# A change to a kernel

A Trainium2 kernel in raw Bass. Each change is traced through the code before it is run; then its result is given, and at the end why.

## The inputs

From the reference program:

~~~python
kernel_name = 'mk_cond_resid_d4_seqx_r8_958dd9'
~~~

The reference program's inputs, by name, type and shape:

~~~text
x: float32 [128, 32, 256]
itok_B_1_198: int32 [128]
itok_Bx257_0_4111: int32 [128, 257]
itok_B_37_3939: int32 [128]
itok_B_0_6: int32 [128]
itok_B_0_7: int32 [128]
fside_8xS_0: float32 [8, 32]
L0_cond_weights: float32 [200, 32, 32]
L1_cond_Wq: float32 [256, 256]
L1_cond_Wk: float32 [128, 256]
L1_cond_Wv: float32 [128, 256]
L1_cond_Wo: float32 [256, 256]
L1_cond_q_norm_scale: float32 [32]
L1_cond_k_norm_scale: float32 [32]
L1_cond_k_blocks: float32 [4112, 4, 16, 32]
L1_cond_v_blocks: float32 [4112, 4, 16, 32]
L2_cond_W: float32 [256, 256]
L2_cond_A: float32 [8, 16, 256]
L2_cond_Bm: float32 [8, 256, 16]
L2_cond_scalings: float32 [8]
L3_cond_weights: float32 [8, 32, 32]
~~~

## The kernel

This version passes the check below. Parts that the changes do not touch are left out, as marked.

~~~python
import numpy as np
import concourse.bass as bass
from concourse import mybir
from contextlib import ExitStack
F32 = mybir.dt.float32
I32 = mybir.dt.int32
ALU = mybir.AluOpType
ACT = mybir.ActivationFunctionType
AX = mybir.AxisListType
P = 128
B, T, D = 128, 32, 256
ROWS = B * T
BPT = P // T
TILES = ROWS // P
G, GSZ, HD = 4, 2, 32
# ... lines 16 to 18 left out
BLK = 16
# ... lines 20 to 27 left out
WS = 3
NW = B * WS
RS = 11
RSP = 12
KEYS = RS * BLK
KC = KEYS // 2
PH = 4
# ... lines 35 to 40 left out
RANK = 16
NAD = P // RANK
# ... lines 43 to 56 left out
def build(nc, a):
    ctx = ExitStack()
    with ctx:
        def sb(name, shape, dt=F32):
            return ctx.enter_context(nc.sbuf_tensor(name, shape, dt))
        def sem(name):
            return ctx.enter_context(nc.semaphore(name))
# ... lines 64 to 73 left out
        writer_keys = dram("writer_keys", [NW])
        block_rows = dram("block_rows", [NW * BLK, 2 * KV])
        block_rows_by_b = block_rows.rearrange("(b j o) e -> j b (o e)", j=WS, o=BLK)
# ... lines 77 to 81 left out
        k_slots = dram("k_slots", [2, B * RSP], I32)
        v_slots = dram("v_slots", [2, B * G * RSP], I32)
        ident = sb("ident", [P, P])
# ... lines 85 to 103 left out
        slot_idx = sb("slot_idx", [P, PH, 2 * 3 + 2 * RSP], I32)
        slot_now = sb("slot_now", [P, 2 * 3 + 2 * RSP], I32)
# ... lines 106 to 108 left out
        w_idx = sb("w_idx", [P, WS], I32)
        idx_cols = sb("idx_cols", [P, 4], I32)
        arena = sb("arena", [P, 25600])
        rows_all = arena[:, 0:12288].rearrange("p (j e) -> p j e", j=WS)
        rows_kv = arena[:, 0:12288].rearrange("p (j o n e) -> p j n o e", j=WS, o=BLK, n=2)
        blk_k = arena[:, 12288:18432].rearrange("p (j e) -> p j e", j=WS)
        blk_v = arena[:, 18432:24576].rearrange("p (j e) -> p j e", j=WS)
        k_raw = arena[:, 0:6144].rearrange("p (u g o d) -> p u g o d", u=3, g=G, o=BLK)
        v_raw = arena[:, 6144:11776]
# ... lines 118 to 132 stand in the diff
        hot_w = small[:, 544:544 + NBLK]
        iota_row = small[:, 816:816 + NBLK]
        wkey_bc = small[:, 1088:1088 + NW]
        order_bc = small[:, 1472:1472 + NW]
        scrap = small[:, 1856:1856 + NW]
        m_bc = small[:, 2240:2240 + B]
        tmp_bc = small[:, 2368:2368 + B]
        read_blk = small[:, 2496:2496 + RSP]
        read_w = small[:, 2512:2512 + RSP]
        wblk = small[:, 2528:2528 + WS]
        wkey = small[:, 2532:2532 + WS]
        own_w = small[:, 2540:2540 + WS]
        limits = small[:, 2544:2553].rearrange("p (n j) -> p n j", j=WS)
# ... lines 146 to 157 left out
        same_key = small[:, 2880:2880 + NW]
        later_key = small[:, 544:544 + NW]
        table_i = sb("table_i", [P, NBLK], I32)
        kv_bc_i = sb("kv_bc_i", [P, 2, B], I32)
        r_int = sb("r_int", [P, 2 * RSP + 2 * G * RSP], I32)
# ... lines 163 to 166 left out
        PAIRS = TILES // 2
# ... lines 168 to 177 left out
        qt = [cut(at, 512).rearrange("p (h r) -> p h r", h=GSZ) for at in (6656, 7168, 1024, 4096)]
# ... lines 179 to 201 left out
        q_bd = [q_area[:, 1024 * s:1024 * s + 1024].rearrange("p (b g n) -> p b g n", b=BPT, g=G) for s in range(2)]
        oT_ph = small[:, 0:GSZ * PROWS].rearrange("p (h r) -> p h r", h=GSZ)
        low = small[:, GSZ * PROWS:GSZ * PROWS + 512]
        bank = [ctx.enter_context(nc.psum_tensor(f"bank{i}", [P, 512], F32)) for i in range(8)]
        names = """weights_in qkv_in const_in table_in kv_in idx_in w0_gath w3_gath w0_eye w3_eye w0_out w3_out w0_in w3_in b3_in
            w0_clear w3_clear row_const tab_const pool_const ident_ready pool_step held wtr_done wtr_moved w_eye dve_pre
            angles_ready act_pre dve_tab keys_out keys_back xt_in0 xt_in1 xt_in2 xt_in3 l0_done x1_ready x1_out0 x1_out1
# ... lines 209 to 215 stand in the diff
            o_moved y_done y_moved lo_done lo_moved x3_done x3_moved l3_done l3_moved out_done0 out_done1""".split()
        S = {n: sem(n) for n in names}
        block = ctx.enter_context(nc.Block())
        def rounds(do, last):
            for r in range(last):
                do(r, r % 4, lambda lo, hi=99: lo <= r < hi)
# ... lines 222 to 228 left out
        wtr = []
        for c in range(2):
            for oc in range(2):
                wtr.append((wq_n[:, oc, c * P:c * P + P],
                            wqkv[:, c, 0:D].rearrange("p (h g d) -> p g h d", h=GSZ, g=G)[:, 2 * oc:2 * oc + 2], True))
            wtr.append((wk_n[:, c * P:c * P + P], wqkv[:, c, D:D + KV], False))
            wtr.append((wv_n[:, c * P:c * P + P], wqkv[:, c, D + KV:D + 2 * KV], False))
        for oc in range(2):
            for h in range(GSZ):
                wtr.append((wo_p[:, oc, h, :],
                            woT[:, h, oc * P:oc * P + P], False))
            for c in range(2):
                wtr.append((w_n[:, oc, c * P:c * P + P], wT[:, c, oc * P:oc * P + P], False))
            wtr.append((a_n[:, oc * P:oc * P + P], aT[:, oc, :], False))
# ... lines 243 to 249 stand in the diff
                             (kv_col[:, 0:1], a["itok_B_37_3939"].rearrange("(b o) -> b o", o=1))):
                sp.dma_start(dst, src).then_inc(S["table_in"], 16)
            lens = a["itok_B_37_3939"].rearrange("(o b) -> o b", o=1)
            sp.dma_start(kv_bc_i[:, 0, :], lens.broadcast_to([P, B])).then_inc(S["kv_in"], 16)
# ... lines 254 to 259 stand in the diff
                        sp.wait_ge(S["l0_done"], r - 3)
                    sp.dma_start(xt[s4], x_rows[PAIR * r:PAIR * r + PAIR, :].rearrange("(i p) d -> p i d", p=P)
                                 ).then_inc(S[f"xt_in{s4}"], 16)
                if on(3, PAIRS + 3):
                    here = r - 3
# ... lines 265 to 271 stand in the diff
                                     (bm_n[:, 0], a["L2_cond_Bm"].rearrange("n (c p) r -> c p n r", p=P)[0]),
                                     (bm_n[:, 1], a["L2_cond_Bm"].rearrange("n (c p) r -> c p n r", p=P)[1])):
                        sp.dma_start(dst, src).then_inc(S["weights_in"], 16)
            rounds(a1, PAIRS + 3)
            for s in range(2):
                sp.wait_ge(S[f"x1_out{s}"], 16 * (PAIRS // 2))
            def a2(r, s4, on):
                if on(0, PAIRS):
                    if on(4):
                        sp.wait_ge(S["q_done"], r - 3)
                    elif on(2):
                        sp.wait_ge(S["kv_done"], PAIRS)
                    sp.dma_start(x1q[s4], x1_T.rearrange("c p r -> p c r")[:, :, PAIR * r:PAIR * r + PAIR]
                                 ).then_inc(S[f"x1_in{s4}"], 16)
# ... lines 286 to 297 stand in the diff
                for j in range(BPT):
                    sp.dma_start(w3_bd[T * j:T * j + T, :, T * j:T * j + T],
                                 w3_by_b.rearrange("(i j) (t d) -> j t i d", j=BPT, d=T)[j][:, bass.ds(ph * 8, 8), :]
                                 ).then_inc(S["w3_in"], 16)
            def store(ph, i):
                sp.wait_ge(S["l3_moved"], 8 * ph + i + 1)
                sp.dma_start(out_rows[bass.ds(ph * PROWS + i * P, P), :], o_t[i % 2]).then_inc(S[f"out_done{i % 2}"], 16)
            def load_q(ph, half):
                sp.dma_start(qT_ph[:, :, half * UROWS:(half + 1) * UROWS],
                             q_T.rearrange("h p r -> p h r")[:, :, bass.ds(ph * PROWS + half * UROWS, UROWS)]).then_inc(S[f"q_in{half}"], 16)
            def load_x1(ph, half):
                sp.dma_start(xT_ph[:, :, half * UROWS:(half + 1) * UROWS],
                             x1_T.rearrange("c p r -> p c r")[:, :, bass.ds(ph * PROWS + half * UROWS, UROWS)]
                             ).then_inc(S[f"x1_unit{half}"], 16)
            def phase(ph, later, more):
                if later:
                    sp.wait_ge(S["x3_done"], 8 * ph - 4)
                load_x1(ph, 0)
                if later:
                    for i in range(4, 8):
                        store(ph - 1, i)
                    sp.wait_ge(S["x3_done"], 8 * ph)
                load_x1(ph, 1)
                if later:
                    sp.wait_ge(S["l3_done"], 8 * ph)
                else:
                    sp.wait_ge(S["w3_clear"], 1)
                load_w3(ph)
                if more:
                    sp.wait_ge(S["qbd_ready"], 8 * ph + 4)
# ... lines 328 to 330 left out
                if more:
                    sp.wait_ge(S["qbd_ready"], 8 * ph + 8)
# ... lines 333 to 339 left out
            for s in range(2):
                sp.wait_ge(S[f"out_done{s}"], 16 * PH * 4)
        @block.gpsimd
        def _(pool):
# ... lines 344 to 362 left out
            link(g.memset(ident[:, :], 0.0))
            link(g.affine_select(out=ident[:, :], in_=ident[:, :], compare_op=ALU.not_equal, fill=1.0, base=0,
                                 pattern=[[-1, P]], channel_multiplier=1))
            g.engine_nop().then_inc(S["ident_ready"], 1)
            g.iota(order_bc, pattern=[[1, WS], [WS, B]], base=1, channel_multiplier=0,
                   allow_small_or_imprecise_dtypes=True).then_inc(S["row_const"], 1)
            g.iota(own_w, pattern=[[1, WS]], base=1, channel_multiplier=WS,
                   allow_small_or_imprecise_dtypes=True).then_inc(S["row_const"], 1)
# ... lines 371 to 377 stand in the diff
            g.indirect_dma_start(gathered[:, 1, :], None, a["L3_cond_weights"].rearrange("s c d -> s (c d)"),
                                 bass.IndirectOffsetOnAxis(ap=idx_cols[:, 1:2], axis=0),
                                 bounds_check=7, oob_is_err=False).then_inc(S["w3_gath"], 16)
# ... lines 381 to 392 stand in the diff
                g.tensor_tensor(w_n[:, oc, oc * P:oc * P + P], w_n[:, oc, oc * P:oc * P + P], ident[:, :], op=ALU.add
                                ).then_inc(S["w_eye"], 1)
                for h in range(GSZ):
                    g.tensor_copy(wo_p[:, oc, h, :].rearrange("p (g d) -> p g d", g=G),
                                  wo_n[:, oc, :].rearrange("p (g h d) -> p g h d", g=G, h=GSZ)[:, :, h, :]).then_inc(S["w_eye"], 1)
            pool.wait_ge(S["w3_gath"], 32)
            for j in range(BPT):
                m = mask_wide[T * j:T * j + T, :]
                link(g.memset(m, 0.0))
                link(g.affine_select(out=m, in_=m, compare_op=ALU.is_ge, fill=NEG, base=OFFS,
                                     pattern=[[-1, KEYS + OFFS]], channel_multiplier=1))
# ... lines 404 to 410 stand in the diff
                for i in range(2):
                    g.indirect_dma_start(block_rows, bass.IndirectOffsetOnAxis(ap=row_idx[:, 2 * r + i:2 * r + i + 1], axis=0),
                                         kv_o[r][:, i, :], None, bounds_check=NW * BLK - 1, oob_is_err=False
                                         ).then_inc(S["rows_out"], 16)
                if r == 0:
                    link(g.memset(head_scale[:, :], SCALE))
                    link(g.affine_select(out=head_scale[:, :], in_=head_scale[:, :], compare_op=ALU.is_ge, fill=0.0, base=0,
                                         pattern=[[-T, BPT]], channel_multiplier=1))
                    link(g.affine_select(out=head_scale[:, :], in_=head_scale[:, :], compare_op=ALU.is_ge, fill=0.0, base=T - 1,
# ... lines 420 to 428 stand in the diff
                              rows_kv[:, j, 1, :, :].rearrange("p o (g d) -> p g o d", g=G)).then_inc(S["v_spread"], 1)
                pool.wait_ge(S["v_spread"], j + 1)
                pool.dma_start(merged_v.rearrange("(b j) e -> j b e", j=WS)[j], blk_v[:, j, :]).then_inc(S["merged_v_out"], 16)
            pool.wait_ge(S["slots_back"], 64)
            pool.wait_ge(S["k_spread"], WS)
            def gather(n, i):
                done = ("orig_in", "merged_in")[n]
                if i < 3:
                    g.indirect_dma_start(k_raw[:, i].rearrange("p g o d -> p (g o d)"), None, (k_by_block, merged_k)[n],
                                         bass.IndirectOffsetOnAxis(ap=slot_now[:, 3 * n + i:3 * n + i + 1], axis=0),
                                         bounds_check=(CACHE, NW)[n] - 1, oob_is_err=False).then_inc(S[done], 16)
                else:
                    r = i - 3
                    c = 6 + RSP * n + r
                    g.indirect_dma_start(v_raw[:, ROW_G * r:ROW_G * (r + 1)], None, (v_by_head, merged_v_by_head)[n],
                                         bass.IndirectOffsetOnAxis(ap=slot_now[:, c:c + 1], axis=0),
                                         bounds_check=(CACHE, NW)[n] * G - 1, oob_is_err=False).then_inc(S[done], 16)
            NG = 3 + RS
            g.tensor_copy(slot_now[:, :], slot_idx[:, 0, :]).then_inc(S["slots_now"], 1)
# ... lines 448 to 451 left out
            pool.wait_ge(S["merged_k_out"], 16 * WS)
            pool.wait_ge(S["merged_v_out"], 16 * WS)
            for i in range(NG):
                gather(1, i)
            pool.wait_ge(S["qtr_done"], PAIRS)
            def phase(ph, later, more):
                for b in range(PB + 1):
                    if b < PB:
# ... lines 460 to 464 left out
                        g.tensor_tensor(masks[b % 8], mask_wide[:, bass.ds(at, KEYS)],
                                        cols[:, 15:16].broadcast_to([P, KEYS]), op=ALU.add).then_inc(S["mask_ready"], 1)
# ... lines 467 to 487 left out
        def _(pe):
# ... lines 489 to 491 left out
            for n in range(NQKV):
                if n >= 4:
                    pe.wait_ge(S["wtr_moved"], n - 3)
                nc.tensor.transpose(bank[n % 4][:, 0:P], wtr[n][0], ident[:, :]).then_inc(S["wtr_done"], 1)
            pe.wait_ge(S["wtr_moved"], NQKV)
            pe.wait_ge(S["w0_in"], 16 * 2 * BPT)
            def a1(r, s4, on):
                s = s4 % 2
                if on(0, PAIRS):
                    if on(2):
                        pe.wait_ge(S["x1_ready"], r - 1)
                    pe.wait_ge(S[f"xt_in{s4}"], 16 + 4 * (r - s4))
                    for i in range(2):
                        for c in range(2):
                            last = mm(bank[s][:, c * PAIR + i * P:c * PAIR + i * P + P], xt[s4][:, i, c * P:c * P + P],
                                      w0_bd[r // 8][:, (2 * r + i) % 16, :], start=True, stop=True)
                    last.then_inc(S["l0_done"], 1)
                if on(1, PAIRS + 1):
                    pe.wait_ge(S["x1_ready"], r)
# ... lines 511 to 513 left out
                    for i in range(2):
                        for c in range(2):
                            last = mm(bank[2 + (r - 1) % 4][:, i * 256:i * 256 + 256], x1t[1 - s][:, c, i * P:i * P + P],
                                      wqkv[:, c, D:2 * D], start=c == 0, stop=c == 1)
                    last.then_inc(S["kv_done"], 1)
# ... lines 519 to 532 stand in the diff
                    pe.wait_ge(S[f"x1_in{s4}"], 16 + 4 * (r - s4))
                    if on(4):
                        pe.wait_ge(S["dve_q"], 5 * (r - 4) + 2)
                    else:
                        pe.wait_ge(S["dve_a"], 5 * (PAIRS - 4 + r) + 2)
                        pe.wait_ge(S["v_copied"], PAIRS - 3 + r)
                    for i in range(2):
                        for c in range(2):
                            last = mm(bank[2 + s4][:, i * 256:i * 256 + 256], x1q[s4][:, c, i * P:i * P + P],
                                      wqkv[:, c, 0:D], start=c == 0, stop=c == 1)
                    last.then_inc(S["q_done"], 1)
                if on(2, PAIRS + 2):
                    pe.wait_ge(S["q_ready"], r - 1)
# ... lines 546 to 552 stand in the diff
                                                       q_o[s][:, i, h * P:h * P + P], ident[:, :])
                    last.then_inc(S["qtr_done"], 1)
            rounds(a2, PAIRS + 2)
            def finish(w, piece, first):
# ... lines 557 to 559 left out
                if what == "y":
# ... lines 561 to 565 left out
                    for h in range(GSZ):
                        last = mm(bank[5 + q][:, :], woT[:, h, q * P:q * P + P], oT_ph[:, h, r0:r0 + UROWS],
                                  start=h == 0, stop=h == GSZ - 1)
                    last.then_inc(S["y_done"], 1)
                elif what == "lo":
                    pe.wait_ge(S["y_moved"], 2 * unit + 2)
                    for c in range(2):
                        last = mm(bank[5][:, :], aT[:, c, :], xT_ph[:, c, r0:r0 + UROWS], start=c == 0, stop=c == 1)
                    last.then_inc(S["lo_done"], 1)
                elif what == "x3":
# ... lines 576 to 581 left out
                    mm(bank[6][:, 0:D], low[:, q * P:q * P + P], bT[:, :], start=False, stop=True).then_inc(S["x3_done"], 1)
                else:
                    pe.wait_ge(S["x3_moved"], 4 * unit + q + 1)
                    pe.wait_ge(S["w3_in"], 16 * BPT * turn)
                    if q or not first:
                        pe.wait_ge(S["l3_moved"], 4 * unit + q)
                    mm(bank[7][:, 0:D], w3_bd[:, 4 * half + q, :], x3[q % 2], start=True, stop=True).then_inc(S["l3_done"], 1)
# ... lines 589 to 599 left out
            def phase(ph, later, more):
# ... lines 601 to 603 left out
                for step in range(STEPS):
                    b = step
                    if b < PB:
                        if b % BPT == 0:
                            pe.wait_ge(S["qbd_ready"], 8 * ph + b // BPT + 1)
# ... lines 609 to 666 left out
        def _(dve):
# ... lines 668 to 693 left out
            v.tensor_scalar(wkey[:, 2:3], wkey[:, 2:3], -1.0, None, ALU.add).then_inc(S["dve_tab"], 1)
# ... lines 695 to 720 left out
            dve.wait_ge(S["keys_back"], 16)
# ... lines 722 to 740 left out
            dve.wait_ge(S["key_step"], 4 * WS + 1)
# ... lines 742 to 773 left out
            def rotate_heads(heads, table, at, chain):
                v.tensor_tensor(by_head(rot_c, heads), by_head(nrm, heads),
                                table[:, 0, at, :][:, :, None, :].broadcast_to([P, 2, heads, HD]), op=ALU.mult).then_inc(S[chain], 1)
# ... lines 777 to 781 left out
            def a1(r, s4, on):
                s = s4 % 2
                if on(1, PAIRS + 1):
                    dve.wait_ge(S["sq_done"], r)
                    v.reduce_sum(ssum[1 - s][:, 0:2 * G], sq[1 - s][:, 0:2 * KV].rearrange("p (h d) -> p h d", d=HD), axis=AX.X
                                 ).then_inc(S["ms_done"], 1)
                if on(2, PAIRS + 2):
# ... lines 789 to 792 left out
                    v.reciprocal(rstd[s][:, 0:2 * G], rtmp[s][:, 0:2 * G]).then_inc(S["dve_a"], 1)
                if r == 2:
                    dve.wait_ge(S["idx_turned"], 1)
                    for j in range(BPT):
                        v.tensor_copy(row_idx[T * j:T * j + T, :], bank[7][0:T, j:B:BPT]).then_inc(S["idx_ready"], 1)
# ... lines 798 to 800 left out
                if on(2, PAIRS + 2):
                    dve.wait_ge(S["dve_a"], base + 1)
                    ps = bank[2 + (s4 - 2) % 4][:, :].rearrange("p (i h d) -> p i h d", i=2, d=HD)
                    scale_heads(ps[:, :, 0:G, :], G, rstd[s][:, 0:2 * G], "dve_a")
                    dve.wait_ge(S["dve_a"], base + 2)
                    rotate_heads(G, tables, slice(2 * r - 4, 2 * r - 2), "dve_a")
                if on(6):
                    match_step(r - 6)
# ... lines 809 to 815 stand in the diff
            link(v.tensor_scalar(idx_cols[:, 3:4], kv_col[:, 1:2], 4, None, ALU.logical_shift_right))
            link(v.tensor_copy(cols[:, 2:3], idx_cols[:, 3:4]))
            link(v.tensor_scalar(adapt[:, :], n_idx_bc[:, :], cols[:, 2:3], cols[:, 0:1], ALU.is_equal, ALU.mult))
# ... lines 819 to 822 left out
            for n, t in enumerate((r_a, r_b)):
                link(v.tensor_copy(r_int[:, RSP * n:RSP * n + RSP].rearrange("p (q u) -> p q u", u=3),
                                   t.rearrange("p (u q) -> p q u", u=3)))
                for g in range(G):
                    link(v.tensor_scalar(r_int[:, 24 + 48 * n + RSP * g:24 + 48 * n + RSP * g + RSP], t, float(G), float(g),
                                         ALU.mult, ALU.add))
            v.engine_nop().then_inc(S["dve_tab"], 1)
            def a2(r, s4, on):
                s = s4 % 2
                if on(1, PAIRS + 1):
                    dve.wait_ge(S["qsq_done"], r)
                    v.reduce_sum(ssum[1 - s][:, 0:2 * H], sq[1 - s].rearrange("p (h d) -> p h d", d=HD), axis=AX.X
                                 ).then_inc(S["qms_done"], 1)
                if on(2, PAIRS + 2):
                    base = 5 * (r - 2)
                    dve.wait_ge(S["qsqrt_done"], r - 1)
                    if on(3):
                        dve.wait_ge(S["q_ready"], r - 2)
                    else:
                        dve.wait_ge(S["rows_ready"], PAIRS)
                    v.reciprocal(rstd[s], rtmp[s]).then_inc(S["dve_q"], 1)
                    dve.wait_ge(S["dve_q"], base + 1)
                    ps = bank[2 + (s4 - 2) % 4][:, :].rearrange("p (i h d) -> p i h d", i=2, d=HD)
                    scale_heads(ps, H, rstd[s], "dve_q")
                    dve.wait_ge(S["dve_q"], base + 2)
                    rotate_heads(H, q_tables, slice(2 * r - 4, 2 * r - 2), "dve_q")
                    dve.wait_ge(S["dve_q"], base + 5)
                    if on(4):
                        dve.wait_ge(S["qtr_done"], r - 3)
                    v.tensor_tensor(q_o[s].rearrange("p i n -> p (i n)"), rot_c, rot_s, op=ALU.add).then_inc(S["q_ready"], 1)
# ... lines 853 to 879 left out
            def move_keys(ph, u, later):
# ... lines 881 to 883 left out
                for o4 in (1, 3):
                    n = 4 * u + o4
                    dve.wait_ge(S["ktr_done"], 12 * ph + n + 1)
                    v.tensor_copy(
                        kT[:, :, u * 64:u * 64 + 16 * q].rearrange("p b (r o) -> p b r o", o=BLK)[:, :, :, 4 * o4:4 * o4 + 4],
                        bank[n % 2][:, :].rearrange("p (o b r) -> p b r o", o=4, r=4)[:, :, 0:q, :]).then_inc(S["ktr_moved1"], 1)
            def expand(ph, q4):
                if q4 % 4 == 0:
                    dve.wait_ge(S[f"q_in{q4 // 4}"], 16 * (ph + 1))
                if q4 >= 2:
                    dve.wait_ge(S["s_done"], ph * PB + BPT * (q4 - 1))
# ... lines 895 to 900 left out
            def phase(ph, later, more):
                for step in range(STEPS + 1):
# ... lines 903 to 939 left out
                    if b >= 0 and b % 8 == 7:
# ... lines 941 to 944 left out
                        v.tensor_copy(oT_ph[:, :, 256 * i8:256 * i8 + 256].rearrange("p h (b t) -> p b h t", b=8),
                                      bank[4][:, :].rearrange("p (b h t) -> p b h t", b=8, h=GSZ)).then_inc(S["o_moved"], 1)
# ... lines 947 to 967 left out
        def _(act):
            s_ = nc.scalar
            for n, name in enumerate(("itok_B_1_198", "itok_B_0_7")):
                act.dma_start(idx_cols[:, n:n + 1], a[name].rearrange("(b o) -> b o", o=1)).then_inc(S["idx_in"], 16)
            ones = lambda n: a[n].rearrange("(o d) -> o d", o=1)
            act.dma_start(gain[:, 0, :], ones("L1_cond_q_norm_scale").broadcast_to([P, HD])).then_inc(S["const_in"], 16)
            act.dma_start(gain[:, 1, :], ones("L1_cond_k_norm_scale").broadcast_to([P, HD])).then_inc(S["const_in"], 16)
            act.dma_start(n_idx_bc[:, :], ones("itok_B_0_6").broadcast_to([P, B])).then_inc(S["const_in"], 16)
            act.dma_start(cols[:, 0:1], a["L2_cond_scalings"].rearrange("(n o) -> n o", o=1)[:, None, :].broadcast_to([NAD, RANK, 1])
                          ).then_inc(S["const_in"], 16)
            act.wait_ge(S["w0_gath"], 16)
# ... lines 979 to 994 stand in the diff
            for half in range(2):
                s_.activation(tables[:, 0, :, 16 * half:16 * half + 16], turn_c, ACT.Sin).then_inc(S["act_pre"], 1)
# ... lines 997 to 1003 stand in the diff
                    s_.activation(dst, src, ACT.Copy).then_inc(S["wtr_moved"], 1)
            for n in range(NQKV):
                move_weight(n)
            act.wait_ge(S["w3_gath"], 32)
            s_.activation(gathered[:, 1, 0::T + 1], gathered[:, 1, 0::T + 1], ACT.Identity, bias=1.0).then_inc(S["w3_eye"], 1)
            act.wait_ge(S["w3_eye"], 1)
            act.dma_start(w3_by_b, gathered[:, 1, :]).then_inc(S["w3_out"], 16)
            act.dma_start(b3_by_b, gathered_b).then_inc(S["w3_out"], 16)
            def a1(r, s4, on):
                s = s4 % 2
# ... lines 1014 to 1020 stand in the diff
                        act.wait_ge(S["dve_a"], 5 * (r - 4) + 1)
                    s_.activation(rtmp[s][:, 0:2 * G], ssum[s][:, 0:2 * G], ACT.Sqrt, scale=1.0 / HD, bias=eps_t[:, 0:1]
                                  ).then_inc(S["sqrt_done"], 1)
                if on(0, PAIRS):
# ... lines 1025 to 1028 left out
                    elif on(0, 1):
                        act.wait_ge(S["w3_out"], 32)
                    s_.activation(x1t[s].rearrange("p c r -> p (c r)"), bank[s][:, :], ACT.Copy).then_inc(S["x1_ready"], 1)
                if on(1, PAIRS + 1):
                    act.wait_ge(S["kv_done"], r)
                    if on(3):
                        act.wait_ge(S["ms_done"], r - 2)
# ... lines 1036 to 1057 stand in the diff
                              rows_kv[:, j, 0, :, :].rearrange("p o (g d) -> p g o d", g=G), ACT.Copy).then_inc(S["k_spread"], 1)
                act.wait_ge(S["k_spread"], j + 1)
# ... lines 1060 to 1069 stand in the diff
                    act.wait_ge(S["qms_done"], r - 1)
                    if on(4):
                        act.wait_ge(S["dve_q"], 5 * (r - 4) + 1)
                    else:
                        act.wait_ge(S["dve_a"], 5 * PAIRS)
                    s_.activation(rtmp[s], ssum[s], ACT.Sqrt, scale=1.0 / HD, bias=eps_t[:, 0:1]).then_inc(S["qsqrt_done"], 1)
                if on(0, PAIRS):
                    act.wait_ge(S["q_done"], r + 1)
                    if on(2):
                        act.wait_ge(S["qms_done"], r - 1)
# ... lines 1080 to 1092 stand in the diff
                what, q = piece
                if what == "x3":
                    act.wait_ge(S["x3_done"], 4 * unit + q + 1)
                    if q > 1 or not first:
                        act.wait_ge(S["l3_done"], 4 * unit + q - 1)
                    s_.activation(x3[q % 2], bank[6][:, 0:D], ACT.Copy).then_inc(S["x3_moved"], 1)
                elif what == "l3":
# ... lines 1100 to 1102 left out
                    s_.activation(o_t[q % 2], bank[7][:, 0:D], ACT.Identity, bias=b3_all[:, bass.ds(q0 + q, 1)]
                                  ).then_inc(S["l3_moved"], 1)
            def sort_keys(ph, u, later):
# ... lines 1106 to 1111 left out
                s_.activation(k_perm[u % 2][1].rearrange("p o (g d) -> p o g d", g=G),
                     k_raw[:, u, :, 8:16, :].rearrange("p g o d -> p o g d"), ACT.Copy).then_inc(S["k_sorted0"], 1)
            def move_keys(ph, u, later):
# ... lines 1115 to 1117 left out
                for o4 in (0, 2):
                    n = 4 * u + o4
                    act.wait_ge(S["ktr_done"], 12 * ph + n + 1)
                    s_.activation(
                        kT[:, :, u * 64:u * 64 + 16 * q].rearrange("p b (r o) -> p b r o", o=BLK)[:, :, :, 4 * o4:4 * o4 + 4],
                        bank[n % 2][:, :].rearrange("p (o b r) -> p b r o", o=4, r=4)[:, :, 0:q, :], ACT.Copy).then_inc(S["ktr_moved0"], 1)
            def phase(ph, later, more):
                for step in range(STEPS + 1):
# ... lines 1126 to 1129 left out
                    if step < len(VTR):
                        for n in range(sum(VTR[:step]), sum(VTR[:step + 1])):
                            if n % 2 == 0:
# ... lines 1133 to 1136 left out
                                s_.activation(vK[0:KC, c, 4 * d4:4 * d4 + 4, :].rearrange("p d n -> p (d n)"), bank[2 + n % 3][0:KC, :],
                                              ACT.Copy).then_inc(S["vtr_moved0"], 1)
# ... lines 1139 to 1148 left out
                    if 0 <= b < PB:
# ... lines 1150 to 1154 left out
                        s_.activation(pT[b % 2][0:KC, :], bank[2 + b % 2][0:KC, :], ACT.Copy).then_inc(S["pt_moved"], 1)
# ... lines 1156 to 1187 left out
~~~

## The check

Each version is built for the chip and then run in the instruction-level simulator with its race detector on. The run must end, and the outputs must be finite and agree with the reference within bounds. A version can fail by a data race, a semaphore race, a deadlock, NaN or inf, wrong values, a read of memory that it has not written, or a refusal by the build. The simulator fills memory that was never written with NaN and refuses most reads of bytes that still belong to an earlier tile.

## Change 1, to the kernel above

~~~diff
--- before.py
+++ after.py
@@ -118,15 +118,16 @@
         kT = arena[:, 11776:17408].rearrange("p (b k) -> p b k", b=PB)
         vK = arena[:, 17408:25600].rearrange("p (c d n) -> p c d n", c=2, d=HD)
         ring = sb("ring", [P, 8032])
-        stage = ring[:, 4608:7680]
+        stage = ring[:, 4608:5632]
         wq_n = stage[:, 0:512].rearrange("p (c n) -> p c n", c=2)
         wk_n = stage[:, 512:768]
         wv_n = stage[:, 768:1024]
-        wo_n = stage[:, 1024:1536].rearrange("p (c n) -> p c n", c=2)
-        w_n = stage[:, 1536:2048].rearrange("p (c n) -> p c n", c=2)
-        a_n = stage[:, 2048:2304]
-        wo_p = stage[:, 2560:3072].rearrange("p (c h n) -> p c h n", c=2, h=GSZ)
-        bm_n = stage[:, 2304:2560].rearrange("p (c n r) -> p c n r", c=2, n=NAD)
+        late = arena[:, 20480:22528]
+        wo_n = late[:, 0:512].rearrange("p (c n) -> p c n", c=2)
+        w_n = late[:, 512:1024].rearrange("p (c n) -> p c n", c=2)
+        a_n = late[:, 1024:1280]
+        wo_p = late[:, 1536:2048].rearrange("p (c h n) -> p c h n", c=2, h=GSZ)
+        bm_n = late[:, 1280:1536].rearrange("p (c n r) -> p c n r", c=2, n=NAD)
         small = sb("small", [P, 3264])
         table = small[:, 0:TP]
         hot_r = small[:, 272:272 + NBLK]
@@ -209,7 +210,7 @@
             kv_done sq_done ms_done sqrt_done v_copied dve_a rows_ready reader_step rows_out
             key_step idx_sent idx_turned idx_ready base_sorted base_out rows_in0 rows_in1 rows_in2 k_spread v_spread
             x1_in0 x1_in1 x1_in2 x1_in3 q_done qsq_done
-            qms_done qsqrt_done dve_q q_ready qtr_done qt_ready qt_out0 qt_out1 qt_out2 qt_out3 blk_in0 blk_in1 blk_in2
+            qms_done qsqrt_done dve_q q_ready qtr_done qt_ready qt_out0 qt_out1 qt_out2 qt_out3 blk_in0 blk_in2
             merged_k_out merged_v_out slots_out slots_back q_in0 q_in1 x1_unit0 x1_unit1
             orig_in merged_in slots_now k_sorted0 k_sorted1 ktr_done ktr_moved0 ktr_moved1 vtr_done vtr_moved0
             vtr_moved1 qbd_ready mask_ready s_done shifted_done exp_done inv_done norm_done pt_done pt_moved av_done
@@ -243,7 +244,9 @@
             wtr.append((bm_n[:, oc].rearrange("p n r -> p (n r)"), bT[:, oc * P:oc * P + P], False))
         NWT = len(wtr)
         NQKV = 8
-        SPREAD_AT = 7
+        BASE = (0, 2)
+        SPREAD_AT = 5
+        WTR_AT = 4
         @block.sync
         def _(sp):
             for dst, src in ((table_i[:, :], a["itok_Bx257_0_4111"]),
@@ -254,6 +257,10 @@
             for dst, src in ((wq_n, a["L1_cond_Wq"].rearrange("(c p) d -> p c d", p=P)),
                              (wk_n, a["L1_cond_Wk"]), (wv_n, a["L1_cond_Wv"])):
                 sp.dma_start(dst, src).then_inc(S["qkv_in"], 16)
+            sp.wait_ge(S["dve_tab"], 1)
+            sp.dma_start(writer_keys.rearrange("(j b) -> b j", j=WS), wkey, allow_slow_non_contiguous=True).then_inc(S["keys_out"], 16)
+            sp.wait_ge(S["keys_out"], 16)
+            sp.dma_start(wkey_bc, writer_keys.rearrange("(o w) -> o w", o=1).broadcast_to([P, NW])).then_inc(S["keys_back"], 16)
             def a1(r, s4, on):
                 if on(0, PAIRS):
                     if on(4):
@@ -265,7 +272,7 @@
                     sp.wait_ge(S["x1_ready"], r - 2)
                     sp.dma_start(x1_T.rearrange("c p r -> p c r")[:, :, PAIR * here:PAIR * here + PAIR], x1t[here % 2]
                                  ).then_inc(S[f"x1_out{here % 2}"], 16)
-                if r == 3:
+                if r == 2:
                     for dst, src in ((wo_n, a["L1_cond_Wo"].rearrange("(c p) d -> p c d", p=P)),
                                      (w_n, a["L2_cond_W"].rearrange("(c p) d -> p c d", p=P)),
                                      (a_n, a["L2_cond_A"].rearrange("n r d -> (n r) d")),
@@ -286,12 +293,12 @@
                 if r == 3:
                     sp.wait_ge(S["w3_out"], 32)
                     sp.dma_start(b3_all[:, :], b3_by_b.rearrange("(i j) d -> (j d) i", j=BPT), allow_slow_non_contiguous=True).then_inc(S["b3_in"], 16)
-                if on(5, PAIRS + 5):
-                    here = r - 5
-                    sp.wait_ge(S["qt_ready"], r - 4)
+                if on(6, PAIRS + 6):
+                    here = r - 6
+                    sp.wait_ge(S["qt_ready"], r - 5)
                     sp.dma_start(q_T.rearrange("h p r -> p h r")[:, :, PAIR * here:PAIR * here + PAIR], qt[here % 4]
                                  ).then_inc(S[f"qt_out{here % 4}"], 16)
-            rounds(a2, PAIRS + 5)
+            rounds(a2, PAIRS + 6)
             for s in range(4):
                 sp.wait_ge(S[f"qt_out{s}"], 16 * (PAIRS // 4))
             def load_w3(ph):
@@ -371,7 +378,8 @@
             g.iota(t_io, pattern=[[1, T]], base=0, channel_multiplier=0,
                    allow_small_or_imprecise_dtypes=True).then_inc(S["row_const"], 1)
             pool.wait_ge(S["dve_tab"], 1)
-            for j in range(WS):
+            pool.wait_ge(S["w0_in"], 16 * 2 * BPT)
+            for j in BASE:
                 for dst, src in ((blk_k, k_by_block), (blk_v, v_by_block)):
                     g.indirect_dma_start(dst[:, j, :], None, src, bass.IndirectOffsetOnAxis(ap=w_idx[:, j:j + 1], axis=0),
                                          bounds_check=CACHE - 1, oob_is_err=False).then_inc(S[f"blk_in{j}"], 16)
@@ -381,12 +389,12 @@
             g.indirect_dma_start(gathered_b, None, a["fside_8xS_0"],
                                  bass.IndirectOffsetOnAxis(ap=idx_cols[:, 1:2], axis=0),
                                  bounds_check=7, oob_is_err=False).then_inc(S["w3_gath"], 16)
-            for j in range(WS):
+            for i, j in enumerate(BASE):
                 pool.wait_ge(S[f"blk_in{j}"], 32)
                 for n, blk in enumerate((blk_k, blk_v)):
                     g.tensor_copy(rows_kv[:, j, n, :, :].rearrange("p o (g d) -> p o g d", g=G),
                                   blk[:, j, :].rearrange("p (g o d) -> p o g d", g=G, o=BLK)).then_inc(S["base_sorted"], 1)
-                pool.wait_ge(S["base_sorted"], 2 * j + 2)
+                pool.wait_ge(S["base_sorted"], 2 * i + 2)
                 pool.dma_start(block_rows_by_b[j], rows_all[:, j, :]).then_inc(S["base_out"], 16)
             pool.wait_ge(S["weights_in"], 16 * 5)
             for oc in range(2):
@@ -404,7 +412,7 @@
                 link(g.affine_select(out=m, in_=m, compare_op=ALU.is_ge, fill=NEG, base=WINDOW - 1 - OFFS,
                                      pattern=[[1, KEYS + OFFS]], channel_multiplier=-1))
             pool.wait_ge(S["idx_ready"], BPT)
-            pool.wait_ge(S["base_out"], 16 * WS)
+            pool.wait_ge(S["base_out"], 16 * len(BASE))
             for r in range(PAIRS):
                 pool.wait_ge(S["rows_ready"], r + 1)
                 pool.wait_ge(S["v_copied"], r + 1)
@@ -420,9 +428,21 @@
                                          pattern=[[T, BPT]], channel_multiplier=-1))
                     g.memset(cols[:, 15:16], 0.0).then_inc(S["pool_const"], 1)
                     g.memset(w3_bd[:, :, :], 0.0).then_inc(S["w3_clear"], 1)
+            pool.wait_ge(S["dve_tab"], 2)
+            for n in range(2):
+                pool.dma_start(k_slots[n].rearrange("(b e) -> b e", e=RSP), r_int[:, RSP * n:RSP * n + RSP]).then_inc(S["slots_out"], 16)
+                pool.dma_start(v_slots[n].rearrange("(b e) -> b e", e=G * RSP),
+                               r_int[:, 24 + 48 * n:24 + 48 * n + 48]).then_inc(S["slots_out"], 16)
             pool.wait_ge(S["rows_out"], 16 * TILES)
             for j in range(WS):
                 pool.dma_start(rows_all[:, j, :], block_rows_by_b[j]).then_inc(S[f"rows_in{j}"], 16)
+            pool.wait_ge(S["slots_out"], 64)
+            for n in range(2):
+                pool.dma_start(slot_idx[:, :, 3 * n:3 * n + 3],
+                               k_slots[n].rearrange("(h p u) -> p h u", p=P, u=3)).then_inc(S["slots_back"], 16)
+                pool.dma_start(slot_idx[:, :, 6 + RSP * n:6 + RSP * n + RSP],
+                               v_slots[n].rearrange("(h p r) -> p h r", p=P, r=RSP)).then_inc(S["slots_back"], 16)
+            pool.wait_ge(S["wtr_done"], NWT)
             for j in range(WS):
                 pool.wait_ge(S[f"rows_in{j}"], 16)
                 g.tensor_copy(blk_v[:, j, :].rearrange("p (g o d) -> p g o d", g=G, o=BLK),
@@ -519,14 +539,17 @@
                 if r == 1:
                     pe.wait_ge(S["idx_sent"], 1)
                     nc.tensor.transpose(bank[7][0:T, 0:B], row_to, ident[:, :]).then_inc(S["idx_turned"], 1)
+                n = NQKV + r - WTR_AT
+                if NQKV <= n < NWT:
+                    if n == NQKV:
+                        pe.wait_ge(S["weights_in"], 16 * 5)
+                        pe.wait_ge(S["w_eye"], 6)
+                    elif n == NQKV + 1:
+                        pe.wait_ge(S["idx_ready"], BPT)
+                    else:
+                        pe.wait_ge(S["wtr_moved"], n - 1)
+                    nc.tensor.transpose(bank[6 + n % 2][:, 0:P], wtr[n][0], ident[:, :]).then_inc(S["wtr_done"], 1)
             rounds(a1, PAIRS + 1)
-            pe.wait_ge(S["weights_in"], 16 * 5)
-            pe.wait_ge(S["w_eye"], 6)
-            pe.wait_ge(S["x1_ready"], PAIRS)
-            for n in range(NQKV, NWT):
-                if n >= NQKV + 2:
-                    pe.wait_ge(S["wtr_moved"], n - 1)
-                nc.tensor.transpose(bank[n % 2][:, 0:P], wtr[n][0], ident[:, :]).then_inc(S["wtr_done"], 1)
             def a2(r, s4, on):
                 s = s4 % 2
                 if on(0, PAIRS):
@@ -546,7 +569,7 @@
                     if on(4):
                         pe.wait_ge(S["qt_ready"], r - 3)
                     elif on(2, 3):
-                        pe.wait_ge(S["idx_ready"], BPT)
+                        pe.wait_ge(S["wtr_moved"], NWT)
                     for h in range(GSZ):
                         for i in range(2):
                             last = nc.tensor.transpose(bank[6 + s][:, h * PAIR + i * P:h * PAIR + i * P + P],
@@ -809,7 +832,7 @@
                 if on(2, PAIRS + 2):
                     dve.wait_ge(S["dve_a"], base + 5)
                     if r == 2:
-                        dve.wait_ge(S["base_sorted"], 2 * WS)
+                        dve.wait_ge(S["base_sorted"], 2 * len(BASE))
                     v.tensor_tensor(kv_o[r - 2][:, :, 0:KV], rot_c[:, 0:2 * KV].rearrange("p (i n) -> p i n", i=2),
                                     rot_s[:, 0:2 * KV].rearrange("p (i n) -> p i n", i=2), op=ALU.add).then_inc(S["rows_ready"], 1)
             rounds(a1, PAIRS + 2)
@@ -979,16 +1002,12 @@
             s_.activation(gathered[:, 0, 0::T + 1], gathered[:, 0, 0::T + 1], ACT.Identity, bias=1.0).then_inc(S["w0_eye"], 1)
             act.wait_ge(S["w0_eye"], 1)
             act.dma_start(w0_by_b, gathered[:, 0, :]).then_inc(S["w0_out"], 16)
-            act.wait_ge(S["dve_tab"], 1)
-            act.dma_start(writer_keys.rearrange("(j b) -> b j", j=WS), wkey, allow_slow_non_contiguous=True).then_inc(S["keys_out"], 16)
             act.wait_ge(S["w0_out"], 16)
             act.wait_ge(S["w0_clear"], 2)
             for j in range(BPT):
                 for h in range(2):
                     act.dma_start(w0_bd[h][T * j:T * j + T, :, T * j:T * j + T],
                                   w0_by_b.rearrange("(h i j) (t d) -> h j t i d", j=BPT, h=2, d=T)[h, j]).then_inc(S["w0_in"], 16)
-            act.wait_ge(S["keys_out"], 16)
-            act.dma_start(wkey_bc, writer_keys.rearrange("(o w) -> o w", o=1).broadcast_to([P, NW])).then_inc(S["keys_back"], 16)
             act.wait_ge(S["angles_ready"], 2)
             s_.activation(tables[:, 1, :, 0:16], turn_b, ACT.Sin, scale=-1.0).then_inc(S["act_pre"], 1)
             s_.activation(tables[:, 1, :, 16:32], turn_b, ACT.Sin).then_inc(S["act_pre"], 1)
@@ -997,7 +1016,7 @@
             def move_weight(n):
                 _, dst, by_head = wtr[n]
                 act.wait_ge(S["wtr_done"], n + 1)
-                src = bank[n % (4 if n < NQKV else 2)][:, 0:P]
+                src = bank[n % 4][:, 0:P] if n < NQKV else bank[6 + n % 2][:, 0:P]
                 if by_head:
                     s_.activation(dst, src.rearrange("p (g h d) -> p g h d", g=2, h=2), ACT.Copy).then_inc(S["wtr_moved"], 1)
                 else:
@@ -1014,7 +1033,7 @@
                 if on(2, PAIRS + 2):
                     ps = bank[2 + (s4 - 2) % 4][:, :].rearrange("p (i n) -> p i n", i=2)
                     if r == 2:
-                        act.wait_ge(S["base_sorted"], 2 * WS)
+                        act.wait_ge(S["base_sorted"], 2 * len(BASE))
                     s_.activation(kv_o[r - 2][:, :, KV:2 * KV], ps[:, :, KV:2 * KV], ACT.Copy).then_inc(S["v_copied"], 1)
                     act.wait_ge(S["ms_done"], r - 1)
                     if on(4):
@@ -1036,22 +1055,9 @@
                     ps = bank[2 + (s4 - 1) % 4][:, :].rearrange("p (i n) -> p i n", i=2)
                     s_.activation(sq[1 - s][:, 0:2 * KV].rearrange("p (i n) -> p i n", i=2), ps[:, :, 0:KV], ACT.Square
                                   ).then_inc(S["sq_done"], 1)
+                if NQKV <= NQKV + r - WTR_AT - 1 < NWT:
+                    move_weight(NQKV + r - WTR_AT - 1)
             rounds(a1, PAIRS + 2)
-            for n in range(NQKV, NWT):
-                move_weight(n)
-            def slots_out():
-                act.wait_ge(S["dve_tab"], 2)
-                for n in range(2):
-                    act.dma_start(k_slots[n].rearrange("(b e) -> b e", e=RSP), r_int[:, RSP * n:RSP * n + RSP]).then_inc(S["slots_out"], 16)
-                    act.dma_start(v_slots[n].rearrange("(b e) -> b e", e=G * RSP),
-                                 r_int[:, 24 + 48 * n:24 + 48 * n + 48]).then_inc(S["slots_out"], 16)
-            def slots_back():
-                act.wait_ge(S["slots_out"], 64)
-                for n in range(2):
-                    act.dma_start(slot_idx[:, :, 3 * n:3 * n + 3],
-                                 k_slots[n].rearrange("(h p u) -> p h u", p=P, u=3)).then_inc(S["slots_back"], 16)
-                    act.dma_start(slot_idx[:, :, 6 + RSP * n:6 + RSP * n + RSP],
-                                 v_slots[n].rearrange("(h p r) -> p h r", p=P, r=RSP)).then_inc(S["slots_back"], 16)
             def spread_keys(j):
                 act.wait_ge(S[f"rows_in{j}"], 16)
                 s_.activation(blk_k[:, j, :].rearrange("p (g o d) -> p g o d", g=G, o=BLK),
@@ -1060,10 +1066,6 @@
                 act.dma_start(merged_k.rearrange("(b j) e -> j b e", j=WS)[j], blk_k[:, j, :]).then_inc(S["merged_k_out"], 16)
             def a2(r, s4, on):
                 s = s4 % 2
-                if r == 1:
-                    slots_out()
-                if r == 2:
-                    slots_back()
                 if SPREAD_AT <= r < SPREAD_AT + WS:
                     spread_keys(r - SPREAD_AT)
                 if on(2, PAIRS + 2):
@@ -1080,13 +1082,13 @@
                     else:
                         act.wait_ge(S["ms_done"], PAIRS)
                     s_.activation(sq[s], bank[2 + s4][:, :], ACT.Square).then_inc(S["qsq_done"], 1)
-                if on(2, PAIRS + 2):
-                    act.wait_ge(S["qtr_done"], r - 1)
-                    here = (s4 - 2) % 4
-                    if on(6):
-                        act.wait_ge(S[f"qt_out{here}"], 4 * (r - 2 - here))
-                    s_.activation(qt[here].rearrange("p h r -> p (h r)"), bank[6 + s][:, :], ACT.Copy).then_inc(S["qt_ready"], 1)
-            rounds(a2, PAIRS + 2)
+                if on(3, PAIRS + 3):
+                    act.wait_ge(S["qtr_done"], r - 2)
+                    here = (s4 - 3) % 4
+                    if on(7):
+                        act.wait_ge(S[f"qt_out{here}"], 4 * (r - 3 - here))
+                    s_.activation(qt[here].rearrange("p h r -> p (h r)"), bank[7 - s][:, :], ACT.Copy).then_inc(S["qt_ready"], 1)
+            rounds(a2, PAIRS + 3)
             act.wait_ge(S["b3_in"], 16)
             def finish(w, piece, first):
                 unit, q0 = w
~~~

### Trace

1. Hunks in order.
 - `stage` shrinks to `ring[:, 4608:5632]`. `wo_n`, `w_n`, `a_n`, `wo_p`, `bm_n` move to `late = arena[:, 20480:22528]`.
 - Semaphore `blk_in1` goes. `BASE = (0, 2)`, `SPREAD_AT = 5`, `WTR_AT = 4` appear.
 - sync takes over the `writer_keys` store and the `wkey_bc` load (`keys_out`, `keys_back`).
 - The late weight loads move from r 3 to r 2; the `q_T` stores move one round later.
 - gpsimd waits on `w0_in`, fetches and sorts only blocks 0 and 2, and takes over the slot DMAs. It waits `wtr_done` NWT before writing `blk_v`.
 - The late PE transposes go into the `a1` rounds on banks 6 and 7, and their moves into scalar's `a1`.
 - The `base_sorted` thresholds become 4, and the `qt` copy runs one round later from `bank[7 - s]`.

2. Space of `late`. It is 2048 columns: `wo_n` 0:512, `w_n` 512:1024, `a_n` 1024:1280, `bm_n` 1280:1536, `wo_p` 1536:2048, all disjoint. `blk_v` is `arena[:, 18432:24576]` with 2048 columns per j, so `blk_v[:, 1]` is 20480:22528, exactly `late`. Does a gather still write there? `for j in BASE` skips 1. The next writer is gpsimd's copy into `blk_v[:, 1, :]`, now behind `pool.wait_ge(S["wtr_done"], NWT)`, so every transpose read has completed. Earlier tenants: sync reaches r 2 only after `dve_tab` 1, the same condition under which the old gather wrote these bytes.

3. Does `kv_o` overlap `late`? Its definition is left out. Sixteen pairs of 2 x 256 columns are 8192, and 12288 + 8192 = 20480 would just touch it. Its guards `base_sorted` fit a buffer over `blk_k` and `blk_v`, but the placement is not printed.

4. Base counts. Sorting i=0 gives `base_sorted` 2 and i=1 gives 4, with waits `2 * i + 2` of 2 and 4. Vector and scalar wait `2 * len(BASE)` = 4. `base_out` reaches 32 = `16 * len(BASE)`. `blk_in0` and `blk_in2` each reach 32. No printed line names `blk_in1`.

5. Is block 1 ever in need of its base? A batch writes T = 32 consecutive rows over blocks of 16, starting at offset s in 0..15 of block 0. Block 1 takes run positions 16-s to 31-s, always all 16 rows. So its base contributes nothing, provided those rows land in its own slot. `row_idx` comes from left-out lines using `same_key` and `later_key`. If two batches share a physical block, the earlier slot (b, 1) may receive no rows. `rows_all[:, 1, :]` would then load unwritten DRAM for that batch, which is copied into `merged_k` and `merged_v`. Whether such a slot is ever selected by `slot_now` depends on left-out lines; a lookup by last writer would not select it. This stays open.

6. Keys on sync. `table_in` and `kv_in` DMAs are issued before `sp.wait_ge(S["dve_tab"], 1)`, so vector can reach it. `keys_out` 16 is awaited before the broadcast read, as the Trainium skill's page "DMA: Bandwidth & Descriptors" requires for one DMA reading another's output. Vector's `keys_back` 16 still holds.

7. New gpsimd wait on `w0_in`. Scalar's chain is `w0_gath`, `w0_eye`, `w0_out`, `w0_clear` 2. From the row iotas to the wait, the printed gpsimd code supplies none of these, nor does the printed code after it, so any gpsimd supplier stands in the left-out head, ahead of the wait. No cycle shows.

8. Late transposes. Per oc there are 2 + 2 + 1 + 1 = 6 entries, so NWT = 8 + 12 = 20. PAIRS = 16. PE issues n = r + 4 for r 4..15, n 8..19; scalar moves n = r + 3 for r 5..16. Both ranges fit (17 and 18 rounds).
 - n 8: bank 6, after `weights_in` 80 (five DMAs) and `w_eye` 6 (3 per oc).
 - n 9: bank 7, last read by vector's `row_idx` copies; `idx_ready` BPT closes it.
 - n 10: `wtr_moved` 9 means n 8 has left bank 6. n 19: `wtr_moved` 18 covers n 17.
 The printed `a1` matmuls use banks 0..5. Scalar reads `bank[6 + n % 2]`, matching.

9. Can that cycle? PE round 6 waits `wtr_moved` 9, from the end of scalar round 5, which needs `wtr_done` 9 (PE round 4), `l0_done` 6 and `kv_done` 5 (PE round 5). All earlier. PE round 4 waits for `w_eye`, for which gpsimd needs `weights_in`, issued by sync in round 2, and the base gathers; neither needs PE round 4.

10. Destinations `woT`, `wT`, `aT`, `bT` are now written from round 5 rather than after `a1`. Their placement is left out, so an overlap with an `a1` buffer cannot be judged from the printed lines.

11. `qt` shift. Item k is transposed in PE round k+2 into `bank[6 + k % 2]`. Scalar takes it in round k+3, where s = 1 - k%2, so `bank[7 - s]` is 6 + k%2. `qtr_done` r-2 = k+1. PE at item k waits `qt_ready` r-3 = k-1, so item k-2 has left the bank. Item 4 (r 7): `qt_out0` at 4*(4-0) = 16, one store. Item 15 falls in r 18, inside 19 rounds. Sync stores item r-6 after `qt_ready` r-5; the last is r 21, inside 22.
 PE round r needs scalar round r-1, which needs `q_done` r from PE round r-1. Scalar round r needs sync's store of round r-1. No cycle.

12. First `a2` write to bank 6 is at r 2 behind `wtr_moved` NWT; bank 7 follows on the same queue. The printed path to the phases passes through `qt_out`, hence `qt_ready` 16, before `q_in`.

13. Slot DMAs on gpsimd. `dve_tab` 2 comes from vector after `a1`, which needs no later gpsimd work in printed lines. Four stores give `slots_out` 64, awaited before four loads give `slots_back` 64, awaited before `slot_now`. There is no cast; all are I32. Scalar's `spread_keys` in rounds 5..7 waits for `rows_in`, which needs only `rows_out` and `dve_tab` 2, neither dependent on scalar's `a2`.

14. Weighing. Every printed count, bank and WAR edge closes. The riskiest new access is the arena tenancy of `late`, closed by `pool.wait_ge(S["wtr_done"], NWT)`. The remaining doubts are the unseeded slot (b, 1) under shared blocks, where NaN would be the symptom, and the unseen placements of `kv_o` and the transposed weights. The forecast is a pass, with NaN the likeliest alternative.

Verdict before the run: it passes the check (chance of passing: 70 in 100).

### Result

The version produced NaN or inf.

~~~text
NonfiniteError: block_rows has 180224 nan elements, 34.375%
~~~

## Why change 1 failed

Another version passed the same check. Against the failing version:

~~~diff
--- before.py
+++ after.py
@@ -395,7 +395,8 @@
                     g.tensor_copy(rows_kv[:, j, n, :, :].rearrange("p o (g d) -> p o g d", g=G),
                                   blk[:, j, :].rearrange("p (g o d) -> p o g d", g=G, o=BLK)).then_inc(S["base_sorted"], 1)
                 pool.wait_ge(S["base_sorted"], 2 * i + 2)
-                pool.dma_start(block_rows_by_b[j], rows_all[:, j, :]).then_inc(S["base_out"], 16)
+                for to in ((j,), (j, 1))[i]:
+                    pool.dma_start(block_rows_by_b[to], rows_all[:, j, :]).then_inc(S["base_out"], 16)
             pool.wait_ge(S["weights_in"], 16 * 5)
             for oc in range(2):
                 g.tensor_tensor(w_n[:, oc, oc * P:oc * P + P], w_n[:, oc, oc * P:oc * P + P], ident[:, :], op=ALU.add
@@ -412,7 +413,7 @@
                 link(g.affine_select(out=m, in_=m, compare_op=ALU.is_ge, fill=NEG, base=WINDOW - 1 - OFFS,
                                      pattern=[[1, KEYS + OFFS]], channel_multiplier=-1))
             pool.wait_ge(S["idx_ready"], BPT)
-            pool.wait_ge(S["base_out"], 16 * len(BASE))
+            pool.wait_ge(S["base_out"], 16 * WS)
             for r in range(PAIRS):
                 pool.wait_ge(S["rows_ready"], r + 1)
                 pool.wait_ge(S["v_copied"], r + 1)
~~~

The Gpsimd queue loads every slot with `pool.dma_start(rows_all[:, j, :], block_rows_by_b[j])`. After the change, base data is stored only `for i, j in enumerate(BASE)`, with `BASE = (0, 2)`. Slot 1 therefore holds only what the `row_idx` scatter puts there.

One `block_rows_by_b[j]` slice has 128 × 4096 = 524288 elements. The reported 180224 is 34.375% of that, or 44 × 4096. This fits 44 of the 128 middle slots receiving no row, and the load for j = 1 reading them. The message names only the tensor, so the slice is likely. That their rows go to another batch's slot with the same key is also likely, because the `row_idx` lines are left out.

The deciding rule is the stated check: memory never written holds NaN.

Both hunks repair it. `for to in ((j,), (j, 1))[i]` also stores block 2's rows into slot 1, and the wait becomes `16 * WS` = 48, matching three stores, so the scatter follows them. The unwritten read is removed, but the bytes are filler: block 2's base, not block 1's. That version passes, so on this input the checked outputs tolerate wrong finite data there. Without the added store, whether the unwritten slots reach an output depends on unprinted selection lines (not run).

The trace in hindsight. Step 5 reached the place. It stated that "the earlier slot (b, 1) may receive no rows" and that `rows_all[:, 1, :]` "would then load unwritten DRAM". It then made the outcome depend on whether `slot_now` selects such a slot.

That was the wrong test. The load `block_rows_by_b[j]` runs for all j and all 128 batches before any selection, and the check fails a read of memory that the version has not written. The removed base store was the only printed write that covered every slot (b, 1) regardless of `row_idx`. The presence of `same_key` and `later_key` suggested that rows can be redirected.

Step 4 matched `base_out` to 32, which proves the waits consistent but not the coverage of `block_rows`. Step 14 then ranked the arena tenancy of `late` above this read and forecast a pass. The doubts on `kv_o` and the transposed weights are untouched by the repair, and that version passes.

To carry over. When a change drops an initial store because a later indexed scatter should overwrite it, check that the scatter covers every element of each following unconditional load, including slots whose rows may be redirected. Whether a later lookup selects those slots does not excuse the load under this check.
